# A change to a kernel

A Trainium2 kernel in raw Bass. Each change is traced through the code before it is run; then its result is given, and at the end why.

## The inputs

From the reference program:

~~~python
kernel_name = 'mk_recurrent_d1_jaxref_r4_818ee7'
_drawn_inputs = setup_inputs
def setup_inputs(seed: int=0):
    np.random.seed(seed)
    _w = jnp.asarray
    def _L0_attn_setup():
        import jax, jax.numpy as jnp
        import numpy as np
        THETA_BASE = 10000.0
        def _rope_tables(head_dim, seq_len):
            inv_freq = 1.0 / THETA_BASE ** (jnp.arange(0, head_dim, 2, dtype=jnp.float32) / head_dim)
            pos = jnp.arange(seq_len, dtype=jnp.float32)
            angles = pos[:, None] * inv_freq[None, :]
            angles = jnp.concatenate([angles, angles], axis=1)
            return (jnp.cos(angles), jnp.sin(angles))
        def _apply_rope(x, cos, sin):
            hd = x.shape[-1]
            x1, x2 = (x[..., :hd // 2], x[..., hd // 2:])
            rotated = jnp.concatenate([-x2, x1], axis=-1)
            return x * cos + rotated * sin
        key = jax.random.key(seed)
        ks = jax.random.split(key, 5)
        b, s, d = (2, 512, 256)
        x = jax.random.normal(ks[0], (b, s, d), dtype=jnp.float32)
        scale = 1.0 / np.sqrt(d)
        W_q = jax.random.normal(ks[1], (d, d), dtype=jnp.float32) * scale
        W_k = jax.random.normal(ks[2], (d, d), dtype=jnp.float32) * scale
        W_v = jax.random.normal(ks[3], (d, d), dtype=jnp.float32) * scale
        W_o = jax.random.normal(ks[4], (d, d), dtype=jnp.float32) * scale
        return {'x': x, 'W_q': W_q, 'W_k': W_k, 'W_v': W_v, 'W_o': W_o}
    _L0_attn_in = _L0_attn_setup()
    def _L0_ffn_setup():
        import jax, jax.numpy as jnp
        import numpy as np
        DIM = 256
        MLP_MULT = 4
        NUM_EXPERTS = 8
        EXPERT_HIDDEN = MLP_MULT * DIM // NUM_EXPERTS
        key = jax.random.key(seed)
        k_x, k_r, k_fc, k_pj = jax.random.split(key, 4)
        x = jax.random.normal(k_x, (4, 1024, DIM), dtype=jnp.float32)
        w_router = jax.random.normal(k_r, (NUM_EXPERTS, DIM), dtype=jnp.float32) * (1.0 / np.sqrt(DIM))
        w_fc = jax.random.normal(k_fc, (NUM_EXPERTS, EXPERT_HIDDEN, DIM), dtype=jnp.float32) * (1.0 / np.sqrt(DIM))
        w_proj = jax.random.normal(k_pj, (NUM_EXPERTS, DIM, EXPERT_HIDDEN), dtype=jnp.float32) * (1.0 / np.sqrt(EXPERT_HIDDEN))
        return {'x': x, 'w_router': w_router, 'w_fc': w_fc, 'w_proj': w_proj}
    _L0_ffn_in = _L0_ffn_setup()
    _d = {'L0_attn_x': _L0_attn_in['x'], 'L0_attn_W_q': _L0_attn_in['W_q'], 'L0_attn_W_k': _L0_attn_in['W_k'], 'L0_attn_W_v': _L0_attn_in['W_v'], 'L0_attn_W_o': _L0_attn_in['W_o'], 'L0_ffn_w_router': _L0_ffn_in['w_router'], 'L0_ffn_w_fc': _L0_ffn_in['w_fc'], 'L0_ffn_w_proj': _L0_ffn_in['w_proj']}
    _x0 = _d['L0_attn_x']
    _d['L0_attn_x'] = jax.random.normal(jax.random.fold_in(jax.random.key(seed), 1), (16, 1024, 256), dtype=_x0.dtype)
    del _x0
    return _d
def setup_inputs(seed=0):
    import zlib
    import numpy as np
    out = dict(_drawn_inputs(seed))
    spreads = {}
    factors = {}
    for name, (base, spread) in spreads.items():
        noise = np.random.default_rng([zlib.crc32(name.encode()), seed]).standard_normal(out[name].shape)
        drawn = base * np.exp(spread * noise) if base else spread * noise
        out[name] = jnp.asarray(drawn.astype(out[name].dtype))
    for name, factor in factors.items():
        out[name] = (out[name] * factor).astype(out[name].dtype)
    return out
~~~

## The kernel

This version passes the check below. Parts that the changes do not touch are left out, as marked.

~~~python
from contextlib import ExitStack
import numpy as np
import concourse.bass as bass
from concourse import mybir
F32 = mybir.dt.float32
BF16 = mybir.dt.bfloat16
F32R = mybir.dt.float32r
U32 = mybir.dt.uint32
ALU = mybir.AluOpType
ACT = mybir.ActivationFunctionType
P = 128
B, S, D = 16, 1024, 256
H, HD = 16, 16
E, HID = 8, 128
EPS = 1e-5
GH = 4
NG = H // GH
GW = GH * HD
TOK = 512
SUB = TOK // P
NT = B * S // TOK
TPB = S // TOK
DC = D // P
PARTS = 3
SLOT_Q = (0, 0, 0, 1, 1, 2)
SLOT_K = (0, 1, 2, 0, 1, 0)
KS = len(SLOT_Q) * HD
VW = 2 * HD
VP = HD + 1
V_ROW = GH * VP
LOWEST = -3.0e38
NB = S // P
NS = NT * SUB
V_COLS = NB * V_ROW + VW - VP
KM = KS + PARTS
LOADS = 2 * len(SLOT_Q) + 1
LOAD = 16 * LOADS
BLK = 256
NBLK = B * S // BLK + E
def routing_tables(nc, ctx):
    slot = ctx.enter_context(nc.sbuf_tensor("slot", [P, NS], U32))
    block_expert = ctx.enter_context(nc.sbuf_tensor("block_expert", [P, NBLK], U32))
    return slot, block_expert
XS = 8
def expert_operands(nc, ctx):
    xs_sb = ctx.enter_context(nc.sbuf_tensor("xs_sb", [P, XS, BLK // P, D], F32))
    w_all = ctx.enter_context(nc.sbuf_tensor("w_all", [P, E, DC * HID + D], F32))
    xs_loaded = [ctx.enter_context(nc.semaphore(f"xs_loaded{r}")) for r in range(XS)]
    weights_loaded = ctx.enter_context(nc.semaphore("weights_loaded"))
# ... lines 50 to 52 left out
def constants(nc, ctx):
    ident_f = ctx.enter_context(nc.sbuf_tensor("ident_f", [P, P], F32))
    ident_b = ctx.enter_context(nc.sbuf_tensor("ident_b", [P, P], BF16))
    mask = ctx.enter_context(nc.sbuf_tensor("mask", [P, S], F32))
    return ident_f, ident_b, mask
def first_operands(nc, ctx):
    q = ctx.enter_context(nc.sbuf_tensor("q_st0", [KM, S // 512, GH * 512], BF16))
    k = ctx.enter_context(nc.sbuf_tensor("k_st0", [KM, S // 512, GH * 512], BF16))
# ... lines 61 to 66 stand in the diff
        dst, part = (q, k)[a], (SLOT_Q, SLOT_K)[a][slot]
        src = parts_dram[:, a, part].rearrange("(b c) (d g h) t -> b g d c (h t)", c=TPB, g=NG, h=GH)[b, r]
        sp.dma_start(dst[slot:KS:len(SLOT_Q)], src).then_inc(loaded, 16)
# ... lines 70 to 83 stand in the diff
    w_all_raw = sb("w_all_raw", [P, DC, NQKV])
    w_all_hl = [sb(f"w_all_{n}", [P, DC, NQKV], F32R) for n in ("hi", "lo")]
    rope_sb = sb("rope_sb", [P, 2, S])
# ... lines 87 to 95 left out
    xT_hl = [sb(f"xT_{n}", [P, 2, DC, TOK], F32R) for n in ("hi", "lo")]
    rope_s = sb("rope_s", [P, 2, 2, TOK])
    roped = sb("roped", [P, 2, 2, TOK])
# ... lines 99 to 130 stand in the diff
    w_hi_cut = sem("w_hi_cut")
    w_lo_cut = sem("w_lo_cut")
    consts_zeroed = sem("consts_zeroed")
    consts_ready = sem("consts_ready")
# ... lines 135 to 143 left out
    logits_ready = sem("logits_ready")
    v_ready = sem("v_ready")
    qk_ready = sem("qk_ready")
    qk_used = sem("qk_used")
    product = sem("product")
    part1_done = sem("part1_done")
    rest_ready = sem("rest_ready")
    part2_done = sem("part2_done")
    part3_done = sem("part3_done")
# ... lines 153 to 162 stand in the diff
        return [w[:, c, a * D:(a + 1) * D].rearrange("p (d g h) -> p g d h", g=NG, h=GH) for w in w_all_hl]
    IDENT, ONES, CONSTS = 1, 4, 9
    CUTS = 2 * DC + 1
    FIRST_GROUP_AT = 10
    NM = 2 * NT
    block = ctx.enter_context(nc.Block())
    @block.sync
    def _(sp):
        def load_x(t):
            sp.dma_start(x_sb[:, t % XR], x[t].rearrange("(s p) d -> p s d", p=P)).then_inc(x_loaded[t % XR], 16)
        def store_xn(t):
            sp.dma_start(xn_dram[t], xn[:, t % 2].rearrange("p s d -> p (s d)")).then_inc(xn_stored[t % 2], 16)
# ... lines 175 to 181 left out
        sp.dma_start(w_all_raw[:], w_all.rearrange("(c p) n -> p c n", p=P)).then_inc(w_loaded, 16)
        load_x(1)
        sp.dma_start(rope_sb[:], rope).then_inc(tables_loaded, 16)
        sp.dma_start(ids_sb[:], expert_ids).then_inc(tables_loaded, 16)
# ... lines 186 to 343 left out
    def _(dve):
# ... lines 345 to 376 left out
        def rotate(m):
            t, a = divmod(m, 2)
            u, at = m % 2, (t % TPB) * TOK
            cos, sin = (rope_sb[:, i, at:at + TOK] for i in range(2))
            first, second = ps_qk[2 * u], ps_qk[2 * u + 1]
# ... lines 382 to 386 left out
            times(rope_s[:, u, 1], first, sin).then_inc(product, 1)
            times(first[:], first, cos).then_inc(product, 1)
# ... lines 389 to 391 left out
            if m >= 2:
                dve.wait_ge(rest_ready, m - 1)
            dve.wait_ge(product, 4 * m + 3)
# ... lines 395 to 415 stand in the diff
                ln_stats(t + 2)
                ln_aggregate(t + 2)
# ... lines 418 to 463 stand in the diff
            if t > 0:
                pe.wait_ge(xT_lo_ready, DC * t)
            for s in subs:
                pe.wait_ge(xn_ready, SUB * t + s + 1)
                for c in range(DC):
                    mm = nc.tensor.transpose(ps_f[c][:, s * P:(s + 1) * P], xn[:, t % 2, s, c * P:(c + 1) * P],
                                             ident[:])
                mm.then_inc(f_ready, 1)
        PASSES = [(c, i, j) for c in range(DC) for i, j in ((0, 0), (0, 1), (1, 0))]
        def three_passes(out, lhs, rhs):
            for c, i, j in PASSES:
                mm = nc.tensor.matmul(out, lhs(i, c), rhs(j, c), start=((c, i, j) == PASSES[0]),
                                      stop=((c, i, j) == PASSES[-1]))
            return mm
        def values(n):
            t, s = divmod(n, SUB)
            if n >= 2:
                pe.wait_ge(v_ready, n - 1)
            three_passes(ps_vr[n % 2][:, 0:D + E], lambda i, c: xT_hl[i][:, t % 2, c, s * P:(s + 1) * P],
                         lambda j, c: w_all_hl[j][:, c, 2 * D:NQKV]).then_inc(vr_ready, 1)
        def heads(m, k):
            t, a = divmod(m, 2)
            cols = slice((2 * a + k) * P, (2 * a + k + 1) * P)
            if m >= 2:
                pe.wait_ge(qk_used, 2 * (m - 2) + k + 1)
            three_passes(ps_qk[2 * (m % 2) + k][:], lambda i, c: w_all_hl[i][:, c, cols],
                         lambda j, c: xT_hl[j][:, t % 2, c, :]).then_inc(qk_ready, 1)
        pe.wait_ge(consts_ready, IDENT)
        transpose_xn(0, range(SUB))
        pe.wait_ge(w_lo_cut, CUTS)
        for m in range(NM):
            t, a = divmod(m, 2)
            pe.wait_ge(xT_lo_ready, DC * (t + 1))
            values(2 * m)
            if a == 1 and t + 1 < NT:
                transpose_xn(t + 1, (2, 3))
            heads(m, 0)
            values(2 * m + 1)
# ... lines 502 to 523 stand in the diff
        return ctx.enter_context(nc.psum_tensor(name, [P, width], F32))
# ... lines 525 to 540 stand in the diff
    PB = 4
    probs = sb("probs", [P, PB, GH, 512])
# ... lines 543 to 548 stand in the diff
    ps_cols = [bank(f"ps_cols{i}") for i in range(CB)]
    ps_ctx = bank("ps_ctx")
# ... lines 551 to 557 stand in the diff
    cols_ready = sem("cols_ready")
    exp_done = sem("exp_done")
    masked = sem("masked")
    pv_done = sem("pv_done")
    ctx_copied = sem("ctx_copied")
    ctx_stored = [sem(f"ctx_stored{c}") for c in range(HALVES)]
# ... lines 564 to 567 left out
    STEPS = []
    for c in range(HALVES):
        for j in range(IB * (c + 1)):
            q0 = max(P * j, 512 * c)
            STEPS.append((c, j, q0, 512 * (c + 1) - q0, len([s for s in STEPS if s[5]]), q0 == P * j))
    NS = len(STEPS)
    HALF_END = [IB, NS]
    N_DIAG = NB
    ITEMS = [(2, 3), (0, 0), (1, 2), (0, 2), (1, 3), (1, 0), (3, 1), (3, 3),
# ... lines 577 to 579 left out
    NI = len(ITEMS)
    MAX_OPS = 4
    HALF_ITEMS = NI // 2
# ... lines 583 to 596 left out
    def events():
        rows, maxima = iter(range(NI)), iter((1, 0))
        steps = iter(range(-1, NS - 1))
        names = {"R": ("row", rows), "M": ("max", maxima), "V": ("values", steps)}
# ... lines 601 to 623 stand in the diff
                last.update({b: (what[0], left[what[0]]) for b in banks})
                placed[what] = (number, banks[0], before)
                pos += len(banks)
                number += 1
            out.append(placed)
        return out
    FIRST_ROWS, *PLACES = place()
    def small_bank(i):
# ... lines 632 to 638 stand in the diff
            body(n, n % RING, n == 0, n == N - 1)
    block = ctx.enter_context(nc.Block())
    CLEARS = NBLK * BLK // (4 * P)
    CLEAR_GROUPS = 9
    CLEARED = CLEARS // CLEAR_GROUPS
    def subs_scattered(n):
        at = [NT * SUB * max(m - CLEAR_GROUPS, 0) // (N - CLEAR_GROUPS) for m in (n, n + 1)]
        return range(*at)
# ... lines 647 to 649 left out
    def _(sp):
# ... lines 651 to 653 left out
        def load_max(n, r, c):
            sp.wait_ge(max_moved, 2 * n + c + 1)
            sp.dma_start(q_st[r][KS:KM, c, :], max_T[:, c, :]).then_inc(max_loaded[c], 16)
        def store_ctx(n, b, r, c):
            sp.wait_ge(ctx_copied, 2 * n + c + 1)
            sp.dma_start(ctx_dram[b * TPB + c, r], ctx_raw[:, c]).then_inc(ctx_stored[c], 16)
        def load_xn(t):
            sp.dma_start(xn_sb[:, t % 2].rearrange("p s d -> p (s d)"), xn_dram[t]).then_inc(xn_loaded[t % 2], 16)
# ... lines 662 to 670 left out
        def group(n, b, r, first, last):
# ... lines 672 to 693 left out
            if n == EXPERT_WEIGHTS_AT:
                for d in range(DC):
                    sp.dma_start(w_all[:, :, d * HID:(d + 1) * HID],
                                 w_fc[d * P:(d + 1) * P].rearrange("p (e h) -> p e h", e=E)).then_inc(weights_loaded, 16)
                sp.dma_start(w_all[:, :, DC * HID:], w_proj).then_inc(weights_loaded, 16)
            if last:
                for u in range(2):
                    sp.wait_ge(scattered[u], 16 * NT * SUB // 2)
# ... lines 702 to 712 left out
    def _(pool):
        for r in range(RING):
            nc.gpsimd.memset(k_st[r][KS:KM], 1.0).then_inc(ones_set, 1)
        pool.wait_ge(ones_set, RING)
        for r in range(1, RING):
            nc.gpsimd.memset(v_st[r][:, NB * V_ROW:], 0.0).then_inc(ones_set, 1)
        pool.wait_ge(ones_set, 2 * RING - 1)
        nc.gpsimd.memset(zeros[:], 0.0).then_inc(zeros_set, 1)
# ... lines 721 to 726 stand in the diff
                pool.indirect_dma_start(out=xs_dram[:, :],
                                        out_offset=bass.IndirectOffsetOnAxis(ap=token_row[:, s:s + 1], axis=0),
                                        in_=xn_sb[:, u, s % SUB, :], in_offset=None).then_inc(scattered[u], 16)
        def group(n, r, first, last):
            for k, (c, j, q0, w, diag_before, diag) in enumerate(STEPS):
                if k == SCATTER_STEP:
                    scatter(n)
                if diag:
                    pool.wait_ge(exp_done, GH * (NS * n + k + 1))
                    pool.nop(nofuse=True)
                    tri = probs[:, k % PB, :, 0:P]
                    nc.gpsimd.affine_select(out=tri, in_=tri, compare_op=ALU.is_ge, fill=0.0, base=0,
                                            pattern=[[0, GH], [1, P]], channel_multiplier=-1).then_inc(masked, 1)
        groups(pool, group)
        for u in range(2):
            pool.wait_ge(scattered[u], 16 * NT * SUB // 2)
    @block.scalar
    def _(act):
        def move_max(n, c, slot, bank):
            act.wait_ge(slot_ready, slot + 1)
# ... lines 747 to 773 left out
    def _(dve):
        def row_item(m, t, slot, bank):
            i, h = ITEMS[t]
            n = (i + 1) * P
            done = NI * m + t
            if done >= 2:
                dve.wait_ge(rows_done, done - 1)
            dve.wait_ge(slot_ready, slot + 1)
            dve.nop(nofuse=True)
            at = h * IB + i % IB
            nc.vector.tensor_tensor_reduce(out=dump[:, done % 2, 0:n], in0=ps_rows[:, 512 * bank:512 * bank + n],
                                           in1=mask[:, S - n:S],
                                           scale=1.0, scalar=LOWEST, op0=ALU.add, op1=ALU.max,
                                           accum_out=row_max[:, i // IB, at:at + 1]).then_inc(rows_done, 1)
        def split_max(m, c, i):
            chain = MAX_OPS * (2 * m + c)
            mp = max_parts[:, c]
            if i == 0:
                dve.wait_ge(rows_done, NI * m + HALF_ITEMS * (c + 1))
                if m > 0:
                    dve.wait_ge(max_moved, 2 * (m - 1) + c + 1)
                nc.vector.tensor_scalar(mp[:, 0], row_max[:, c], -1.0, None, ALU.mult).then_inc(max_chain, 1)
            elif i == 1:
                dve.wait_ge(max_chain, chain + 1)
                nc.vector.scalar_tensor_tensor(max_rest[:, c], row_max[:, c], -1.0, mp[:, 0],
                                               ALU.mult, ALU.subtract).then_inc(max_chain, 1)
            elif i == 2:
                dve.wait_ge(max_chain, chain + 2)
                nc.vector.tensor_scalar(mp[:, 1], max_rest[:, c], 1.0, None, ALU.mult).then_inc(max_chain, 1)
# ... lines 803 to 812 stand in the diff
                    split_max(n, 1, i)
            else:
                for t in range(NI):
                    row_item(n + 1, t, *PLACES[n]["row", t][:2])
                    if t < MAX_OPS:
# ... lines 818 to 823 stand in the diff
        def banks_free(before):
            if before["row"]:
# ... lines 826 to 831 stand in the diff
            q0 = h * 512 + (i % IB) * P
            n = (i + 1) * P
            for c in range((n + 511) // 512):
                w = min(512, n - 512 * c)
                for a in range(0, P, VW):
                    mm = nc.tensor.matmul(ps_rows[a:a + VW, 512 * (bank + c):512 * (bank + c) + w],
                                          q_st[r][0:KS, i // IB, q0 + a:q0 + a + VW],
                                          k_st[r][0:KS, c, h * 512:h * 512 + w], start=True, stop=True,
                                          tile_position=(0, a))
            mm.then_inc(slot_ready, 1)
        def transpose_max(n, c, slot, bank, before):
            banks_free(before)
            pe.wait_ge(max_chain, MAX_OPS * (2 * n + c + 1))
            pe.nop(nofuse=True)
            parts = max_parts[:, c].rearrange("p a n -> p (a n)")
            for a in range(0, PARTS * GH * IB, VW):
# ... lines 848 to 853 stand in the diff
                pe.wait_ge(masked, N_DIAG * n + diag_before + 1)
            else:
                pe.wait_ge(exp_done, GH * (NS * n + k + 1))
# ... lines 857 to 860 left out
            o = q0 - 512 * c
            for h in range(GH):
                mm = nc.tensor.matmul(ps_ctx[VW * h:VW * (h + 1), o:o + w], v_st[r][:, j * V_ROW + VP * h:j * V_ROW + VP * h + VW],
                                      probs[:, k % PB, h, 0:w], start=(j == 0), stop=(j == IB * (c + 1) - 1),
# ... lines 865 to 872 stand in the diff
            r1 = (r + 1) % RING
            if not last:
                pe.wait_ge(operands_loaded[r1], LOAD * ((n + 1) // RING + 1))
            for k, (c, j, q0, w, diag_before, diag) in enumerate(STEPS):
                if j == 0:
                    pe.wait_ge(max_loaded[c], 16 * (n + 1))
                for h in range(GH):
                    if not (first and GH * k + h < CB):
                        pe.wait_ge(exp_done, GH * (NS * n + k) + h - CB + 1)
                    k0 = h * 512 + (j % IB) * P
                    for a in range(0, P, VW):
                        mm = nc.tensor.matmul(ps_cols[(GH * k + h) % CB][a:a + VW, 0:w],
                                              k_st[r][:, j // IB, k0 + a:k0 + a + VW],
# ... lines 886 to 896 stand in the diff
                            values(n - 1, (r - 1) % RING, NS - 1)
        groups(pe, group)
        values(N - 1, RING - 1, NS - 1)
def expert_output_phase(nc, ctx, xs_dram, expert_in, ident, block_expert, g_dram, x, w_o, ctx_dram, token_row,
                        out):
    def sb(name, shape, dt=F32):
        return ctx.enter_context(nc.sbuf_tensor(name, shape, dt))
    def bank(name):
        return ctx.enter_context(nc.psum_tensor(name, [P, 512], F32))
    def sem(name):
        return ctx.enter_context(nc.semaphore(name))
# ... lines 908 to 917 left out
    xs_sb, w_all, xs_loaded, weights_loaded = expert_in
# ... lines 919 to 1122 left out
    def _(pe):
# ... lines 1124 to 1160 left out
        def project(t):
            u = t % 2
            pe.wait_ge(cT_ready, DC * (t + 1))
            for i in range(2):
                if t >= 2:
                    pe.wait_ge(y_used, 2 * (t - 2) + i + 1)
                for s in (2 * i, 2 * i + 1):
                    for c in range(DC):
                        mm = nc.tensor.matmul(ps_y[u][i][:, (s % 2) * D:(s % 2 + 1) * D],
# ... lines 1170 to 1182 left out
        pe.wait_ge(xsT_ready, NBLK)
        spread_inverse(0)
        spread_inverse(1)
        pe.wait_ge(leaky_done, NBLK)
        pe.wait_ge(gated, NBLK)
# ... lines 1188 to 1191 left out
def gated_attention(nc, x, w_all, w_o, w_fc, w_proj, rope, expert_ids, out):
    parts_dram = nc.dram_tensor("parts_dram", (NT, 2, PARTS, D, TOK), BF16, kind="Internal").ap()
    v_dram = nc.dram_tensor("v_dram", (NT, NG, P, SUB * V_ROW), F32, kind="Internal").ap()
    ctx_dram = nc.dram_tensor("ctx_dram", (NT, NG, P, TOK), F32, kind="Internal").ap()
    xn_dram = nc.dram_tensor("xn_dram", (NT, P, SUB * D), F32, kind="Internal").ap()
    xs_dram = nc.dram_tensor("xs_dram", (NBLK * BLK, D), F32, kind="Internal").ap()
    g_dram = nc.dram_tensor("g_dram", (NBLK * BLK, D), F32, kind="Internal").ap()
    x_t = x.rearrange("b (u t) d -> (b u) t d", t=TOK)
    out_t = out.rearrange("b (u t) d -> (b u) t d", t=TOK)
# ... lines 1201 to 1214 stand in the diff
def rope_table():
    inv = (1.0 / np.float32(10000.0) ** (np.arange(0, HD, 2, dtype=np.float32) / np.float32(HD))).astype(np.float32)
    angle = np.arange(S, dtype=np.float32)[:, None] * inv[None, :]
    both = np.stack([np.cos(angle), np.sin(angle)]).transpose(2, 0, 1)
    both = np.broadcast_to(both[:, None], (HD // 2, H, 2, S))
    return np.ascontiguousarray(both.reshape(P, 2, S), dtype=np.float32)
def kernel(**inputs):
# ... lines 1222 to 1238 left out
    args = [nc.dram_tensor(k, v.shape, mybir.dt.from_np(v.dtype), kind="ExternalInput").ap()
            for k, v in arrays.items()]
    args.append(nc.dram_tensor("out_0_dram", (B, S, D), F32, kind="ExternalOutput").ap())
# ... lines 1242 to 1244 left out
~~~

## The check

Each version is built for the chip and then run in the instruction-level simulator with its race detector on. The run must end, and the outputs must be finite and agree with the reference within bounds. A version can fail by a data race, a semaphore race, a deadlock, NaN or inf, wrong values, a read of memory that it has not written, or a refusal by the build. The simulator fills memory that was never written with NaN and refuses most reads of bytes that still belong to an earlier tile. The race detector takes semaphore waits and drains, with what follows from them, as order. Queue order serves between TensorE's matmuls and transposes, except in the row-tile case below; on another engine it does not order a compute instruction's write after an earlier compute instruction's read, whatever the distance. It also counts as data races, when nothing orders them, two engines on one PSUM bank and 32-partition quadrant, reads included; two matmuls from different row tiles of one tiling mode into one bank and quadrant; and two Pool instructions in which different Q7 cores both read or both write the same 16 partitions, the cores being counted from each operand's start partition. A wait on an engine's compute instruction covers its earlier compute instructions. Most reads of SBUF or PSUM bytes last written under another tensor's name are refused, padding included.

## Change 1, to the kernel above

~~~diff
--- before.py
+++ after.py
@@ -61,6 +61,16 @@
     v = ctx.enter_context(nc.sbuf_tensor("v_st0", [P, V_COLS], F32))
     loaded = ctx.enter_context(nc.semaphore("operands_loaded0"))
     return q, k, v, loaded
+def first_maxima(nc, ctx):
+    row_max = ctx.enter_context(nc.sbuf_tensor("row_max", [P, S // 512, GH * 512 // P], F32))
+    dump = ctx.enter_context(nc.sbuf_tensor("dump", [P, 2, S], BF16))
+    rows_done = ctx.enter_context(nc.semaphore("rows_done"))
+    return row_max, dump, rows_done
+def choice(nc, ctx):
+    def sb(name, shape, dt=F32):
+        return ctx.enter_context(nc.sbuf_tensor(name, shape, dt))
+    return (sb("logits", [P, NS, E]), sb("ids_sb", [P, E]), sb("earlier", [P, P], BF16), sb("ones_b", [P, P], BF16),
+            sb("lower_e", [P, E, E]), sb("block_start", [P, B * S // BLK]), sb("block_id", [P, NBLK]))
 def load_operand(sp, i, parts_dram, v_dram, b, r, q, k, v, loaded):
     if i < 2 * len(SLOT_Q):
         a, slot = divmod(i, len(SLOT_Q))
@@ -70,14 +80,16 @@
     else:
         src = v_dram[:, r].rearrange("(b c) p n -> b p c n", c=TPB)[b]
         sp.dma_start(v[:, 0:NB * V_ROW].rearrange("p (c n) -> p c n", c=TPB), src).then_inc(loaded, 16)
-def project_phase(nc, ctx, x, w_all, rope, expert_ids, parts_dram, v_dram, xn_dram, tables, first_in, consts):
+def project_phase(nc, ctx, x, w_all, rope, expert_ids, parts_dram, v_dram, xn_dram, first_in, first_max, chosen_from,
+                  consts):
     def sb(name, shape, dt=F32):
         return ctx.enter_context(nc.sbuf_tensor(name, shape, dt))
     def bank(name):
         return ctx.enter_context(nc.psum_tensor(name, [P, 512], F32))
     def sem(name):
         return ctx.enter_context(nc.semaphore(name))
-    slot, block_expert = tables
+    row_max, dump, rows_done = first_max
+    logits, ids_sb, earlier, ones_b, lower_e, block_start, block_id = chosen_from
     ident, ident_b, mask = consts
     NQKV = w_all.shape[1]
     XR = 3
@@ -99,32 +111,9 @@
     rest = sb("rest", [P, 2, 2 * TOK])
     v_sb = sb("v_sb", [P, 2, NG, SUB, V_ROW])
     parts = sb("parts", [P, 2, 2, PARTS, 2 * TOK], BF16)
-    logits = sb("logits", [P, NS, E])
-    ids_sb = sb("ids_sb", [P, E])
-    ids_low = sb("ids_low", [P, E])
-    best = sb("best", [P, NS])
-    is_best = sb("is_best", [P, NS, E])
-    first_best = sb("first_best", [P, NS])
-    onehot = sb("onehot", [P, E, NS], BF16)
-    earlier = sb("earlier", [P, P], BF16)
-    ones_b = sb("ones_b", [P, P], BF16)
-    lower_e = sb("lower_e", [P, E, E])
-    sub_total = sb("sub_total", [P, E], BF16)
-    before_sub = sb("before_sub", [P, E, NS], BF16)
-    block_start = sb("block_start", [P, B * S // BLK])
-    block_id = sb("block_id", [P, NBLK])
-    exceeds = sb("exceeds", [P, E, B * S // BLK])
-    n_blocks = sb("n_blocks", [P, E])
-    lower_n = sb("lower_n", [P, E, E])
-    first_block = sb("first_block", [P, E])
-    end_block = sb("end_block", [P, E])
-    first_row = sb("first_row", [P, E])
-    past = sb("past", [P, NBLK, E])
-    expert = sb("expert", [P, NBLK])
-    row_of = sb("row_of", [P, E, NS])
-    ps_f = [bank(f"ps_f{i}") for i in range(2)]
+    pairs = [ctx.enter_context(nc.psum_tensor(f"ps_{n}", [P, 1024], F32)) for n in ("f", "vr")]
+    ps_f, ps_vr = [[pair[:, 512 * i:512 * (i + 1)] for i in range(2)] for pair in pairs]
     ps_qk = [bank(f"ps_qk{i}") for i in range(4)]
-    ps_vr = [bank(f"ps_vr{i}") for i in range(2)]
     x_loaded = [sem(f"x_loaded{u}") for u in range(XR)]
     w_loaded = sem("w_loaded")
     tables_loaded = sem("tables_loaded")
@@ -153,10 +142,8 @@
     parts_stored = [sem(f"parts_stored{u}") for u in range(2)]
     v_stored = [sem(f"v_stored{u}") for u in range(2)]
     xn_stored = [sem(f"xn_stored{u}") for u in range(2)]
-    route = sem("route")
-    totals_ready = sem("totals_ready")
-    counts_ready = sem("counts_ready")
-    ranks_ready = sem("ranks_ready")
+    first_scores = sem("first_scores")
+    FIRST_ITEMS = [(i, h) for i in range(NB) for h in range(GH)]
     def by_group(w, a):
         return w[:, :, a * D:(a + 1) * D].rearrange("p c (g d h) -> p c g d h", g=NG, h=GH)
     def cut_columns(c, a):
@@ -395,21 +382,18 @@
             nc.vector.tensor_tensor(roped[:, u, 0], first[:], rope_s[:, u, 0], ALU.subtract).then_inc(qk_used, 1)
             dve.wait_ge(product, 4 * m + 4)
             nc.vector.tensor_tensor(roped[:, u, 1], second[:], rope_s[:, u, 1], ALU.add).then_inc(qk_used, 1)
-        def choose():
-            dve.wait_ge(logits_ready, NS)
-            nc.vector.tensor_reduce(best[:], logits[:], axis=mybir.AxisListType.X, op=ALU.max).then_inc(route, 1)
-            nc.vector.tensor_scalar_add(ids_low[:], ids_sb[:], -float(E)).then_inc(route, 1)
-            dve.wait_ge(route, 2)
-            nc.vector.tensor_tensor(is_best[:], logits[:], best[:].unsqueeze(2).broadcast_to((P, NS, E)),
-                                    ALU.is_equal).then_inc(route, 1)
-            dve.wait_ge(route, 3)
-            nc.vector.tensor_tensor(is_best[:], is_best[:], ids_low[:].unsqueeze(1).broadcast_to((P, NS, E)),
-                                    ALU.mult).then_inc(route, 1)
-            dve.wait_ge(route, 4)
-            nc.vector.tensor_reduce(first_best[:], is_best[:], axis=mybir.AxisListType.X, op=ALU.min).then_inc(route, 1)
-            dve.wait_ge(route, 5)
-            nc.vector.tensor_tensor(onehot[:], first_best[:].unsqueeze(1).broadcast_to((P, E, NS)),
-                                    ids_low[:].unsqueeze(2).broadcast_to((P, E, NS)), ALU.is_equal).then_inc(route, 1)
+        def first_row_item(n):
+            i, h = FIRST_ITEMS[n]
+            width = (i + 1) * P
+            if n >= 2:
+                dve.wait_ge(rows_done, n - 1)
+            dve.wait_ge(first_scores, n + 1)
+            dve.nop(nofuse=True)
+            at = h * (512 // P) + i % (512 // P)
+            nc.vector.tensor_tensor_reduce(out=dump[:, n % 2, 0:width], in0=pairs[n % 2][:, 0:width],
+                                           in1=mask[:, S - width:S],
+                                           scale=1.0, scalar=LOWEST, op0=ALU.add, op1=ALU.max,
+                                           accum_out=row_max[:, i * P // 512, at:at + 1]).then_inc(rows_done, 1)
         for m in range(NM):
             t, a = divmod(m, 2)
             if a == 0 and t + 2 < NT:
@@ -418,46 +402,9 @@
             if a == 1 and t + 1 < NT:
                 xT_lo(t + 1)
             rotate(m)
-        choose()
-        ROUTED = 6
-        dve.wait_ge(totals_ready, 1)
         dve.wait_ge(consts_ready, CONSTS)
-        nc.vector.tensor_copy(sub_total[:], ps_f[0][:, 0:2 * E].rearrange("p (e a) -> p e a", a=2)[:, :, 0])\
-            .then_inc(route, 1)
-        dve.wait_ge(route, ROUTED + 1)
-        nc.vector.tensor_tensor(before_sub[:], earlier[:].unsqueeze(1).broadcast_to((P, E, NS)),
-                                sub_total[:].unsqueeze(2).broadcast_to((P, E, NS)), ALU.mult).then_inc(route, 1)
-        dve.wait_ge(counts_ready, 1)
-        nc.vector.tensor_tensor(exceeds[:], ps_f[1][:, 0:E].unsqueeze(2).broadcast_to((P, E, B * S // BLK)),
-                                block_start[:].unsqueeze(1).broadcast_to((P, E, B * S // BLK)),
-                                ALU.is_gt).then_inc(route, 1)
-        dve.wait_ge(route, ROUTED + 3)
-        nc.vector.tensor_reduce(n_blocks[:], exceeds[:], axis=mybir.AxisListType.X, op=ALU.add).then_inc(route, 1)
-        dve.wait_ge(route, ROUTED + 4)
-        nc.vector.tensor_tensor(lower_n[:], lower_e[:], n_blocks[:].unsqueeze(1).broadcast_to((P, E, E)),
-                                ALU.mult).then_inc(route, 1)
-        dve.wait_ge(route, ROUTED + 5)
-        nc.vector.tensor_reduce(first_block[:], lower_n[:], axis=mybir.AxisListType.X, op=ALU.add).then_inc(route, 1)
-        dve.wait_ge(route, ROUTED + 6)
-        nc.vector.tensor_scalar(first_row[:], first_block[:], float(BLK), None, ALU.mult).then_inc(route, 1)
-        nc.vector.tensor_tensor(end_block[:], first_block[:], n_blocks[:], ALU.add).then_inc(route, 1)
-        dve.wait_ge(route, ROUTED + 8)
-        for j in range(2):
-            dve.wait_ge(ranks_ready, j + 1)
-            nc.vector.tensor_tensor(row_of[:, 4 * j:4 * j + 4], ps_qk[j][:].rearrange("p (e s) -> p e s", e=4),
-                                    first_row[:, 4 * j:4 * j + 4].unsqueeze(2).broadcast_to((P, 4, NS)),
-                                    ALU.add).then_inc(route, 1)
-        nc.vector.tensor_tensor(past[:], block_id[:].unsqueeze(2).broadcast_to((P, NBLK, E)),
-                                end_block[:].unsqueeze(1).broadcast_to((P, NBLK, E)), ALU.is_ge).then_inc(route, 1)
-        dve.wait_ge(route, ROUTED + 11)
-        nc.vector.tensor_tensor(row_of[:], row_of[:], onehot[:], ALU.mult).then_inc(route, 1)
-        nc.vector.tensor_reduce(expert[:], past[:], axis=mybir.AxisListType.X, op=ALU.add).then_inc(route, 1)
-        dve.wait_ge(route, ROUTED + 13)
-        nc.vector.tensor_reduce(best[:], row_of[:].rearrange("p e s -> p s e"), axis=mybir.AxisListType.X,
-                                op=ALU.add).then_inc(route, 1)
-        nc.vector.tensor_scalar(block_expert[:], expert[:], float(E - 1), None, ALU.min).then_inc(route, 1)
-        dve.wait_ge(route, ROUTED + 15)
-        nc.vector.tensor_copy(slot[:], best[:]).then_inc(route, 1)
+        for n in range(len(FIRST_ITEMS)):
+            first_row_item(n)
     @block.tensor
     def _(pe):
         def transpose_xn(t, subs):
@@ -502,22 +449,26 @@
             if a == 0 and t + 1 < NT:
                 transpose_xn(t + 1, (0, 1))
             heads(m, 1)
-        pe.wait_ge(route, 6)
-        pe.wait_ge(consts_ready, CONSTS)
-        for e in range(E):
-            mm = nc.tensor.matmul(ps_f[0][:, 2 * e:2 * e + 2], onehot[:, e, :], ones_b[:, 0:2], start=True, stop=True)
-        mm.then_inc(totals_ready, 1)
-        pe.wait_ge(route, 7)
-        nc.tensor.matmul(ps_f[1][:, 0:E], ones_b[:], sub_total[:], start=True, stop=True).then_inc(counts_ready, 1)
-        pe.wait_ge(route, 8)
-        pe.wait_ge(qk_used, 2 * NM)
-        for j in range(2):
-            nc.tensor.matmul(ps_qk[j][:], earlier[:], onehot[:, 4 * j:4 * j + 4, :].rearrange("p e s -> p (e s)"),
-                             start=True, stop=False)
-            nc.tensor.matmul(ps_qk[j][:], ones_b[:], before_sub[:, 4 * j:4 * j + 4, :].rearrange("p e s -> p (e s)"),
-                             start=False, stop=True).then_inc(ranks_ready, 1)
-def attention_phase(nc, ctx, parts_dram, v_dram, ctx_dram, xn_dram, xs_dram, token_row, w_fc, w_proj, expert_in, first_in,
-                    consts):
+        def first_row_item(n):
+            i, h = FIRST_ITEMS[n]
+            if n >= 2:
+                pe.wait_ge(rows_done, n - 1)
+            q0 = h * 512 + i * P % 512
+            width = (i + 1) * P
+            for c in range((width + 511) // 512):
+                w = min(512, width - 512 * c)
+                for a in range(0, P, VW):
+                    mm = nc.tensor.matmul(pairs[n % 2][a:a + VW, 512 * c:512 * c + w],
+                                          first_in[0][0:KS, i * P // 512, q0 + a:q0 + a + VW],
+                                          first_in[1][0:KS, c, h * 512:h * 512 + w], start=True, stop=True,
+                                          tile_position=(0, a))
+            mm.then_inc(first_scores, 1)
+        pe.wait_ge(first_in[3], LOAD)
+        pe.wait_ge(v_ready, NS)
+        for n in range(len(FIRST_ITEMS)):
+            first_row_item(n)
+def attention_phase(nc, ctx, parts_dram, v_dram, ctx_dram, xn_dram, xs_dram, tables, w_fc, w_proj, expert_in, first_in,
+                    first_max, chosen_from, consts):
     def sb(name, shape, dt=F32):
         return ctx.enter_context(nc.sbuf_tensor(name, shape, dt))
     def bank(name, width=512):
@@ -525,16 +476,18 @@
     def sem(name):
         return ctx.enter_context(nc.semaphore(name))
     N = B * NG
+    SUBS = NT * SUB
     RING = NG
     HALVES = S // 512
     IB = 512 // P
     q_st = [first_in[0]] + [sb(f"q_st{r}", [KM, HALVES, GH * 512], BF16) for r in range(1, RING)]
     k_st = [first_in[1]] + [sb(f"k_st{r}", [KM, HALVES, GH * 512], BF16) for r in range(1, RING)]
     v_st = [first_in[2]] + [sb(f"v_st{r}", [P, V_COLS]) for r in range(1, RING)]
-    dump = sb("dump", [P, 2, S], BF16)
+    row_max, dump, rows_done = first_max
+    token_row, block_expert = tables
+    logits, ids_sb, earlier, ones_b, lower_e, block_start, block_id = chosen_from
     xs_sb, w_all, xs_loaded, weights_loaded = expert_in
     _, ident_b, mask = consts
-    row_max = sb("row_max", [P, HALVES, GH * IB])
     max_parts = sb("max_parts", [P, HALVES, PARTS, GH * IB], BF16)
     max_rest = sb("max_rest", [P, HALVES, GH * IB])
     max_T = sb("max_T", [PARTS * GH * IB, HALVES, P], BF16)
@@ -543,6 +496,22 @@
     ctx_raw = sb("ctx_raw", [P, HALVES, 512])
     xn_sb = sb("xn_sb", [P, 2, SUB, D])
     zeros = sb("zeros", [P, 4 * D])
+    ids_low = sb("ids_low", [P, E])
+    best = sb("best", [P, SUBS])
+    is_best = sb("is_best", [P, SUBS, E])
+    first_best = sb("first_best", [P, SUBS])
+    onehot = sb("onehot", [P, E, SUBS], BF16)
+    sub_total = sb("sub_total", [P, E], BF16)
+    before_sub = sb("before_sub", [P, E, SUBS], BF16)
+    exceeds = sb("exceeds", [P, E, B * S // BLK])
+    n_blocks = sb("n_blocks", [P, E])
+    lower_n = sb("lower_n", [P, E, E])
+    first_block = sb("first_block", [P, E])
+    end_block = sb("end_block", [P, E])
+    first_row = sb("first_row", [P, E])
+    past = sb("past", [P, NBLK, E])
+    expert = sb("expert", [P, NBLK])
+    row_of = sb("row_of", [P, E, SUBS])
     RB = 4
     ps_rows = bank("ps_rows", RB * 512)
     CB = 3
@@ -551,7 +520,10 @@
     ones_set = sem("ones_set")
     operands_loaded = [first_in[3]] + [sem(f"operands_loaded{r}") for r in range(1, RING)]
     slot_ready = sem("slot_ready")
-    rows_done = sem("rows_done")
+    route = sem("route")
+    totals_ready = sem("totals_ready")
+    counts_ready = sem("counts_ready")
+    ranks_ready = sem("ranks_ready")
     max_moved = sem("max_moved")
     max_chain = sem("max_chain")
     max_loaded = [sem(f"max_loaded{c}") for c in range(HALVES)]
@@ -601,23 +573,35 @@
         return [(k, h, (names[x][0], next(names[x][1]))) for k in range(NS) for h in range(GH) for x in ORDER[k][h]]
     EVENTS = events()
     assert "M" not in ORDER[-1][-1]
+    TOTALS, COUNTS, RANKS = (3, 7), (4, 7), ((5, 7), (5, 23))
+    CHOICES = (TOTALS, COUNTS) + RANKS
+    CHOICE_READ = (7, 9, 15, 16)
+    CHOICE_DONE = 22
+    def in_order(n):
+        out = []
+        for k, h, what in EVENTS:
+            if happens(what, n):
+                out.append((k, h, what))
+                if what[0] == "row" and (n, what[1]) in CHOICES:
+                    out.append((k, h, ("choice", CHOICES.index((n, what[1])))))
+        return out
     def in_group(n):
-        return [(k, h, what) for k, h, what in EVENTS if what[0] != "values" and happens(what, n)]
+        return [(k, h, what) for k, h, what in in_order(n) if what[0] != "values"]
     def happens(what, n):
         return not (n == 0 and what == ("values", -1) or
                     n == N - 1 and (what[0] == "row" or what == ("max", 0)))
     def place():
-        uses = [[("row", t) for t in range(NI)] + [("max", 0)]] + \
+        uses = [[("max", 0)]] + \
                [[what for _, _, what in in_group(n)] for n in range(N)]
         out, last, number = [], {}, 0
-        left = {"row": 0, "max": 0}
+        left = {"row": NI, "max": 0, "choice": 0}
         for whats in uses:
             pos, placed = 0, {}
             for what in whats:
                 wide = what[0] == "row" and ITEMS[what[1]][0] >= IB
                 pos += pos % 2 if wide else 0
                 banks = [(pos + i) % RB for i in range(2 if wide else 1)]
-                before = {"row": 0, "max": 0}
+                before = {"row": 0, "max": 0, "choice": 0}
                 for kind, count in [last[b] for b in banks if b in last]:
                     before[kind] = max(before[kind], count)
                 left[what[0]] += 1
@@ -632,7 +616,7 @@
         return ps_rows[:, 512 * i:512 * (i + 1)].bitcast(BF16)
     def moves_after(n, k, h):
         k0, h0 = (k, h - 1) if h > 0 else (k - 1, GH - 1)
-        return [what for kk, hh, what in in_group(n) if (kk, hh) == (k0, h0) and what[0] != "row"]
+        return [what for kk, hh, what in in_group(n) if (kk, hh) == (k0, h0) and what[0] == "max"]
     assert (GH * NS) % CB == 0 and NS % PB == 0
     def groups(eng, body):
         for n in range(N):
@@ -721,6 +705,7 @@
         def scatter(n):
             if n == CLEAR_GROUPS:
                 pool.wait_ge(xs_cleared, 16 * CLEARS)
+                pool.wait_ge(route, CHOICE_DONE)
             for s in subs_scattered(n):
                 t, u = s // SUB, s // SUB % 2
                 pool.wait_ge(xn_loaded[u], 16 * (t // 2 + 1))
@@ -803,10 +788,83 @@
             else:
                 dve.wait_ge(max_chain, chain + 3)
                 nc.vector.tensor_tensor(mp[:, 2], max_rest[:, c], mp[:, 1], ALU.subtract).then_inc(max_chain, 1)
-        for t in range(NI):
-            row_item(0, t, *FIRST_ROWS["row", t][:2])
-            if HALF_ITEMS <= t < HALF_ITEMS + MAX_OPS:
-                split_max(0, 0, t - HALF_ITEMS)
+        def choose(n, t, bank):
+            if (n, t) == (0, 7):
+                nc.vector.tensor_reduce(best[:], logits[:], axis=mybir.AxisListType.X, op=ALU.max).then_inc(route, 1)
+                nc.vector.tensor_scalar_add(ids_low[:], ids_sb[:], -float(E)).then_inc(route, 1)
+            if (n, t) == (0, 23):
+                dve.wait_ge(route, 2)
+                nc.vector.tensor_tensor(is_best[:], logits[:], best[:].unsqueeze(2).broadcast_to((P, SUBS, E)),
+                                        ALU.is_equal).then_inc(route, 1)
+            if (n, t) == (1, 7):
+                dve.wait_ge(route, 3)
+                nc.vector.tensor_tensor(is_best[:], is_best[:], ids_low[:].unsqueeze(1).broadcast_to((P, SUBS, E)),
+                                        ALU.mult).then_inc(route, 1)
+            if (n, t) == (1, 23):
+                dve.wait_ge(route, 4)
+                nc.vector.tensor_reduce(first_best[:], is_best[:], axis=mybir.AxisListType.X,
+                                        op=ALU.min).then_inc(route, 1)
+            if (n, t) == (2, 7):
+                dve.wait_ge(route, 5)
+                nc.vector.tensor_tensor(onehot[:], first_best[:].unsqueeze(1).broadcast_to((P, E, SUBS)),
+                                        ids_low[:].unsqueeze(2).broadcast_to((P, E, SUBS)),
+                                        ALU.is_equal).then_inc(route, 1)
+            if (n, t) == TOTALS:
+                dve.wait_ge(totals_ready, 1)
+                both = ps_rows[:, 512 * bank:512 * bank + 2 * E].rearrange("p (e a) -> p e a", a=2)
+                nc.vector.tensor_copy(sub_total[:], both[:, :, 0]).then_inc(route, 1)
+            if (n, t) == (3, 23):
+                dve.wait_ge(route, 7)
+                nc.vector.tensor_tensor(before_sub[:], earlier[:].unsqueeze(1).broadcast_to((P, E, SUBS)),
+                                        sub_total[:].unsqueeze(2).broadcast_to((P, E, SUBS)), ALU.mult).then_inc(route, 1)
+            if (n, t) == COUNTS:
+                dve.wait_ge(counts_ready, 1)
+                count = ps_rows[:, 512 * bank:512 * bank + E]
+                nc.vector.tensor_tensor(exceeds[:], count.unsqueeze(2).broadcast_to((P, E, B * S // BLK)),
+                                        block_start[:].unsqueeze(1).broadcast_to((P, E, B * S // BLK)),
+                                        ALU.is_gt).then_inc(route, 1)
+            if (n, t) == (4, 15):
+                dve.wait_ge(route, 9)
+                nc.vector.tensor_reduce(n_blocks[:], exceeds[:], axis=mybir.AxisListType.X, op=ALU.add).then_inc(route, 1)
+            if (n, t) == (4, 21):
+                dve.wait_ge(route, 10)
+                nc.vector.tensor_tensor(lower_n[:], lower_e[:], n_blocks[:].unsqueeze(1).broadcast_to((P, E, E)),
+                                        ALU.mult).then_inc(route, 1)
+            if (n, t) == (4, 25):
+                dve.wait_ge(route, 11)
+                nc.vector.tensor_reduce(first_block[:], lower_n[:], axis=mybir.AxisListType.X, op=ALU.add)\
+                    .then_inc(route, 1)
+            if (n, t) == (4, 29):
+                dve.wait_ge(route, 12)
+                nc.vector.tensor_scalar(first_row[:], first_block[:], float(BLK), None, ALU.mult).then_inc(route, 1)
+                nc.vector.tensor_tensor(end_block[:], first_block[:], n_blocks[:], ALU.add).then_inc(route, 1)
+            for j in range(2):
+                if (n, t) == RANKS[j]:
+                    dve.wait_ge(route, 14)
+                    dve.wait_ge(ranks_ready, j + 1)
+                    rank = ps_rows[:, 512 * bank:512 * (bank + 1)].rearrange("p (e s) -> p e s", e=4)
+                    nc.vector.tensor_tensor(row_of[:, 4 * j:4 * j + 4], rank,
+                                            first_row[:, 4 * j:4 * j + 4].unsqueeze(2).broadcast_to((P, 4, SUBS)),
+                                            ALU.add).then_inc(route, 1)
+            if (n, t) == (6, 7):
+                dve.wait_ge(route, 16)
+                nc.vector.tensor_tensor(past[:], block_id[:].unsqueeze(2).broadcast_to((P, NBLK, E)),
+                                        end_block[:].unsqueeze(1).broadcast_to((P, NBLK, E)),
+                                        ALU.is_ge).then_inc(route, 1)
+            if (n, t) == (6, 23):
+                nc.vector.tensor_tensor(row_of[:], row_of[:], onehot[:], ALU.mult).then_inc(route, 1)
+            if (n, t) == (7, 7):
+                dve.wait_ge(route, 18)
+                nc.vector.tensor_reduce(expert[:], past[:], axis=mybir.AxisListType.X, op=ALU.add).then_inc(route, 1)
+            if (n, t) == (7, 23):
+                nc.vector.tensor_reduce(best[:], row_of[:].rearrange("p e s -> p s e"), axis=mybir.AxisListType.X,
+                                        op=ALU.add).then_inc(route, 1)
+            if (n, t) == (8, 3):
+                dve.wait_ge(route, 20)
+                nc.vector.tensor_scalar(block_expert[:], expert[:], float(E - 1), None, ALU.min).then_inc(route, 1)
+                nc.vector.tensor_copy(token_row[:], best[:]).then_inc(route, 1)
+        for i in range(MAX_OPS):
+            split_max(0, 0, i)
         def group(n, r, first, last):
             if last:
                 for i in range(MAX_OPS):
@@ -818,6 +876,8 @@
                         split_max(n, 1, t)
                     if HALF_ITEMS <= t < HALF_ITEMS + MAX_OPS:
                         split_max(n + 1, 0, t - HALF_ITEMS)
+                    bank = PLACES[n]["choice", CHOICES.index((n, t))][1] if (n, t) in CHOICES else None
+                    choose(n, t, bank)
         groups(dve, group)
     @block.tensor
     def _(pe):
@@ -826,6 +886,8 @@
                 pe.wait_ge(rows_done, before["row"])
             if before["max"]:
                 pe.wait_ge(max_moved, before["max"])
+            if before["choice"]:
+                pe.wait_ge(route, CHOICE_READ[before["choice"] - 1])
         def row_item(r, t, slot, bank, before):
             i, h = ITEMS[t]
             banks_free(before)
@@ -848,6 +910,24 @@
                 b = min(a + VW, PARTS * GH * IB)
                 mm = nc.tensor.transpose(small_bank(bank)[a:b, 0:P], parts[:, a:b], ident_b[:], tile_position=(0, a))
             mm.then_inc(slot_ready, 1)
+        def choice_matmul(which, slot, bank, before):
+            banks_free(before)
+            at = ps_rows[:, 512 * bank:512 * (bank + 1)]
+            if which == 0:
+                pe.wait_ge(route, 6)
+                for e in range(E):
+                    mm = nc.tensor.matmul(at[:, 2 * e:2 * e + 2], onehot[:, e, :], ones_b[:, 0:2], start=True, stop=True)
+                mm.then_inc(totals_ready, 1)
+            elif which == 1:
+                pe.wait_ge(route, 7)
+                nc.tensor.matmul(at[:, 0:E], ones_b[:], sub_total[:], start=True, stop=True).then_inc(counts_ready, 1)
+            else:
+                pe.wait_ge(route, 8)
+                j = which - 2
+                nc.tensor.matmul(at, earlier[:], onehot[:, 4 * j:4 * j + 4, :].rearrange("p e s -> p (e s)"),
+                                 start=True, stop=False)
+                nc.tensor.matmul(at, ones_b[:], before_sub[:, 4 * j:4 * j + 4, :].rearrange("p e s -> p (e s)"),
+                                 start=False, stop=True).then_inc(ranks_ready, 1)
         def values(n, r, k):
             c, j, q0, w, diag_before, diag = STEPS[k]
             if diag:
@@ -865,8 +945,6 @@
                                       tile_position=(0, VW * h))
             mm.then_inc(pv_done, 1)
         pe.wait_ge(operands_loaded[0], LOAD)
-        for t in range(NI):
-            row_item(0, t, *FIRST_ROWS["row", t])
         transpose_max(0, 0, *FIRST_ROWS["max", 0])
         pe.wait_ge(ones_set, 2 * RING - 1)
         def group(n, r, first, last):
@@ -886,11 +964,13 @@
                                               q_st[r][:, c, h * 512 + q0 - 512 * c:(h + 1) * 512],
                                               start=True, stop=True, tile_position=(0, a))
                     mm.then_inc(cols_ready, 1)
-                    for what, arg in [e[2] for e in EVENTS if e[:2] == (k, h) and happens(e[2], n)]:
+                    for what, arg in [e[2] for e in in_order(n) if e[:2] == (k, h)]:
                         if what == "row":
                             row_item(r1, arg, *PLACES[n][what, arg])
                         elif what == "max":
                             transpose_max(n + 1 - arg, arg, *PLACES[n][what, arg])
+                        elif what == "choice":
+                            choice_matmul(arg, *PLACES[n][what, arg])
                         elif arg >= 0:
                             values(n, r, arg)
                         else:
@@ -1201,14 +1281,17 @@
     with ExitStack() as whole:
         token_row, block_expert = routing_tables(nc, whole)
         consts = constants(nc, whole)
-        first_in = first_operands(nc, whole)
-        with ExitStack() as ctx:
-            project_phase(nc, ctx, x_t, w_all, rope, expert_ids, parts_dram, v_dram, xn_dram,
-                          (token_row, block_expert), first_in, consts)
         expert_in = expert_operands(nc, whole)
-        with ExitStack() as ctx:
-            attention_phase(nc, ctx, parts_dram, v_dram, ctx_dram, xn_dram, xs_dram, token_row, w_fc, w_proj, expert_in,
-                            first_in, consts)
+        with ExitStack() as first:
+            first_in = first_operands(nc, first)
+            first_max = first_maxima(nc, first)
+            chosen_from = choice(nc, first)
+            with ExitStack() as ctx:
+                project_phase(nc, ctx, x_t, w_all, rope, expert_ids, parts_dram, v_dram, xn_dram, first_in, first_max,
+                              chosen_from, consts)
+            with ExitStack() as ctx:
+                attention_phase(nc, ctx, parts_dram, v_dram, ctx_dram, xn_dram, xs_dram, (token_row, block_expert), w_fc,
+                                w_proj, expert_in, first_in, first_max, chosen_from, consts)
         with ExitStack() as ctx:
             expert_output_phase(nc, ctx, xs_dram, expert_in, consts[0], block_expert, g_dram, x_t, w_o, ctx_dram,
                                 token_row, out_t)
~~~

### Trace

1. The diff, hunk by hunk.
 - New `first_maxima` (row_max, dump, rows_done) and `choice` (logits, ids_sb, earlier, ones_b, lower_e, block_start, block_id), shared by two phases.
 - `project_phase` takes them and drops the routing scratch. `ps_f` and `ps_vr` become halves of two [P,1024] PSUM tensors.
 - Semaphores route, totals_ready, counts_ready and ranks_ready leave it; first_scores arrives.
 - DVE `choose()` and its tail give way to 32 `first_row_item`s into row_max. PE's routing matmuls give way to 32 score items into `pairs[n % 2]`.
 - The attention phase gains the routing scratch, SUBS and the routing semaphores.
 - `in_order` inserts ("choice", i) after chosen rows. `place` starts `left["row"]` at NI and places choices in ps_rows banks.
 - Pool `scatter` waits `route` at 22.
 - DVE `choose(n, t, bank)` is spread over groups 0 to 8, and the initial row loop goes.
 - PE gains a choice term in `banks_free`, `choice_matmul` and its dispatch.
 - Allocation order: expert_in comes before an inner stack `first`.

2. PSUM in the project phase. `pairs` take 2 × 4 KiB = 4 banks and ps_qk takes 4, so 8 of 8. Slices `pair[:, 512*i:512*(i+1)]` are one bank each, so each old use stays inside one bank.

3. SBUF. Expert operands are 8·2·256·4 = 16384 and 8·512·4 = 16384 bytes per partition. The printed project-phase tensors (w_all_raw 6208, its hi/lo 12416, rope_sb 8192, xT_hl 16384, rope_s, roped and rest 24576, v_sb 8704, parts 24576), with x_sb and xn near 20 KiB, give about 121.5 KB. Whole-kernel tables, expert operands and `first` add about 66.7 KB. That is about 188 KB against about 212,800 bytes. Some allocations are left out, so the total cannot be formed, but about 24 KB remains. Attention comes to about 190 KB.

4. First rows in the project phase. Can PE overwrite `pairs` too early? Item 0 writes the ps_f banks. The last transpose into them is t = 31, and PE has passed `pe.wait_ge(xT_lo_ready, DC * (t + 1))` = 64, the same count family that guards reuse in `transpose_xn`. Item 1 writes the ps_vr banks, after `pe.wait_ge(v_ready, NS)` with NS = 128, which is the last of 128 `values`. Item 2 reuses pair 0 after rows_done ≥ 1. Item 31 waits rows_done ≥ 30. The banks are ordered.

5. DVE there: item n waits first_scores ≥ n+1 and, for n ≥ 2, rows_done ≥ n−1, which orders `dump[:, n % 2]`. The accumulator columns `at = h*4 + i % 4`, half i//4, are what attention uses. The mask is read after consts_ready ≥ 9; its writer is left out. PE waits operands_loaded0 ≥ LOAD = 208; the SP issue lines are left out, so nothing rests on them.

6. Start of attention. rows_done is 32 on entry. `split_max(0, 0, i)` needs 16, already met. Does `row_item(1, 0)`, whose item (2,3) writes half 0 of row_max, race with those reads? Its rows_done ≥ 31 wait is now stale and covers nothing new. The reads are in i = 0 and i = 1, though; i = 1 waits max_chain ≥ 1, and i = 2 waits max_chain ≥ 2 on the same engine ahead of row_item. Both reads have finished by then.

7. Route counts. onehot brings 6, sub_total 7, before_sub 8, exceeds 9, n_blocks 10, lower_n 11, first_block 12, first_row and end_block 14, the ranks 15 and 16, past 17, the product 18, expert 19, best 20, block_expert 21, token_row 22. `CHOICE_READ = (7, 9, 15, 16)` matches the four PSUM readers, and CHOICE_DONE = 22 matches. The multiply at (6,23) has no wait of its own, but (6,7) already waited for 16. `best` at (7,23) reads row_of, covered by route ≥ 18 at (7,7).

8. Slot numbers. `place` gives each use a number:
 `placed[what] = (number, banks[0], before)` ... `number += 1`.
 That increment is unconditional and now also runs for ("choice", i), since `in_group` filters out only "values". The unchanged consumers are `dve.wait_ge(slot_ready, slot + 1)` in row_item and `act.wait_ge(slot_ready, slot + 1)` in move_max.

9. Who increments slot_ready? PE `row_item` ends with `mm.then_inc(slot_ready, 1)`, and so does `transpose_max`. `choice_matmul` increments totals_ready, counts_ready or ranks_ready, and never slot_ready. Does anything compensate? Its `slot` parameter is unused and no other printed line increments the semaphore.

10. Run by hand. First max: number 0, slot_ready 1. Groups 0 to 2 hold no choices, so number and count agree. In group 3, let row 7 have number X−1, so slot_ready is X after it. Choice 0 takes number X and leaves slot_ready at X. The next placed use has number X+1, so its reader wants X+2 while its own matmul brings only X+1. The reader is stuck until PE issues one more placed use. With RB = 4 banks PE may manage that, so the first lag can be survived.

11. The lag grows: 1 after (3,7), 2 after (4,7), 3 after (5,7), 4 after (5,23). With lag 4, DVE at row 24 of group 5 wants four further placed uses on PE. The banks go round modulo 4, each use takes one or two, and the fourth further use falls at latest on row 24's own bank. Its `banks_free` waits rows_done for row 24, which DVE has not done. DVE waits slot_ready, PE waits rows_done: a cycle. Wide rows (`ITEMS[...][0] >= IB`, two banks) close it sooner.

12. Is that independent of timing? Counting gives the same. If T uses are placed in all, slot_ready can end at T−4 only, while the last placed use is the last group's ("max", 1) and its ACT reader waits for T. No schedule meets it. Could an earlier lag instead release a reader too soon? No, every shifted wait is for a higher count, so it only delays.

13. Remaining places. `choose` at TOTALS waits totals_ready ≥ 1 after PE's matmul, which follows row 7 in both orders. Bank lookups for (3,7), (4,7), (5,7), (5,23) exist in PLACES. The choice matmuls are bf16 with widths 2, 8 and 512, each inside a bank. The rank pair accumulates with start then stop in one bank. These are sound.

14. Weighing. Nothing printed fails ahead of the slot count. The omitted mask writer and omitted allocations are possible but unsupported faults. The four choice uses consume slot numbers without incrementing slot_ready, which is certain on every schedule. The forecast is a hang, between DVE waiting on slot_ready and PE waiting on rows_done, reached in groups 3 to 5.

Verdict before the run: it deadlocks (chance of passing: 3 in 100).

### Result

The version deadlocked.

~~~text
DeadlockException: Deadlock detected!
simulate(): machine quiescent with 40 timeline(s) still parked — deadlock:
  core 0 I-10402: parked on SemWait { wait: SyncWait { sync_type: semaphore, id: 161, ant_name: Some("pv_done"), wait_mode: sem_ge_imm, wait_value: Some(52), wait_reg: None }, receive_overhead_ns: 4 }
  core 0 I-18230: parked on SemWait { wait: SyncWait { sync_type: semaphore, id: 149, ant_name: Some("slot_ready"), wait_mode: sem_ge_imm, wait_value: Some(156), wait_reg: None }, receive_overhead_ns: 11 }
  core 0 I-29194: parked on SemWait { wait: SyncWait { sync_type: semaphore, id: 110, ant_name: Some("rows_done"), wait_mode: sem_ge_imm, wait_value: Some(176), wait_reg: None }, receive_overhead_ns: 29 }
~~~

## Trying a fix

Steps 8 to 12 found this fault. By the counts, slot_ready at 156 is DVE waiting for row 15 of group 4, lag 2, and rows_done at 176 is PE waiting for that same row. Repair: in place, number only uses whose matmul increments slot_ready.

~~~diff
--- before.py
+++ after.py
@@ -609,5 +609,5 @@
                 placed[what] = (number, banks[0], before)
                 pos += len(banks)
-                number += 1
+                number += what[0] != "choice"
             out.append(placed)
         return out
~~~

Row and max uses keep consecutive numbers that match PE's increments of slot_ready, while choices keep their banks and their own semaphores. The number handed to choice_matmul is unused. No space changes. The run now reaches the ranks and scatter, where a route count or a reused ps_rows bank could still fail; the printed waits and CHOICE_READ agree. The phase handover of logits and ids_sb rests on left-out lines, a modest risk. Chance of passing: 88 in 100.

The patched version passed the check.

The pass confirms that numbering only the uses that increment `slot_ready` ends the hang, and that no second fault lay behind it in the check; the patched version was not run on a chip. The patch cures the fault and gives up no overlap and no part of the change.

## Why change 1 failed

A number that readers turn into a threshold just by adding 1 must count exactly the uses that increment the semaphore waited on. The rule comes from the code: `place` hands out the numbers and the readers wait `slot_ready` for `slot + 1`. The old kernel placed only rows and maxima, which all increment. A chip would hang too: the Trainium skill's page on debugging hangs lists unsatisfiable semaphore waits as a cause; not run.

The trace in hindsight. The forecast was right, by the real cause. Steps 8 and 9 decided it. Steps 10 and 11 worked the cycle at row 24 of group 5 with lag 4, while adding that wide rows close it sooner; the run stopped at lag 2, at row 15 of group 4, inside the "groups 3 to 5" of step 14. The pass of the patched version, which differs in one line, settles for the check the doubts kept open: the SBUF total of step 3, the unprinted mask writer and operand loads of step 5, and the left-out allocations of step 14.

To carry over. When a new kind of use joins a shared numbering that readers turn into semaphore thresholds, check that each kind which takes a number also increments that semaphore, and that each kind which increments it takes a number.
